# A change to a kernel

A Trainium2 kernel in raw Bass. Each change is traced through the code before it is run; then its result is given, and at the end why.

## The inputs

From the reference program:

~~~python
kernel_name = 'mk_lm_tower_d2_tok_ids768_r4_55d991'
~~~

The reference program's inputs, by name, type and shape:

~~~text
x: int32 [32, 128]
mask_BS_i1_0: int32 [32, 128]
L0_tok_tok_w: float32 [30522, 192]
L0_tok_pos_w: float32 [128, 192]
L0_tok_type_w: float32 [2, 192]
L0_tok_gamma: float32 [192]
L0_tok_beta: float32 [192]
L0_attn_Wq: float32 [192, 192]
L0_attn_Wk: float32 [192, 192]
L0_attn_Wv: float32 [192, 192]
L0_ffn_phi: float32 [64, 16, 192]
L0_ffn_ln_g: float32 [64, 192]
L0_ffn_ln_b: float32 [64, 192]
L0_ffn_w1: float32 [64, 192, 384]
L0_ffn_b1: float32 [64, 384]
L0_ffn_w2: float32 [64, 384, 192]
L0_ffn_b2: float32 [64, 192]
L1_attn_w_qkv: float32 [576, 192]
L1_attn_w_proj: float32 [192, 192]
L1_attn_b_proj: float32 [192]
L1_ffn_router_w: float32 [192, 8]
L1_ffn_w1: float32 [8, 192, 768]
L1_ffn_b1: float32 [8, 768]
L1_ffn_w2: float32 [8, 768, 192]
L1_ffn_b2: float32 [8, 192]
~~~

## The kernel

This version passes the check below. Parts that the changes do not touch are left out, as marked.

~~~python
from contextlib import ExitStack
import concourse.bass as bass
from concourse import mybir
import numpy as np
F32 = mybir.dt.float32
F32R = mybir.dt.float32r
I32 = mybir.dt.int32
ALU = mybir.AluOpType
ACT = mybir.ActivationFunctionType
AX_X = mybir.AxisListType.X
ds = bass.ds
P = 128
NB = 32
D = 192
DR = D - P
GB = 4
NG = NB // GB
NE0 = 64
SP_E = 16
NS = NE0 * SP_E
NC = NS // P
# ... lines 22 to 26 left out
CAP = P * NB // NE1
# ... lines 28 to 48 left out
        last = pe.transpose(main[:, j * P:(j + 1) * P], main_of(rows, j), ident[:])
    last.then_inc(turned, 1)
    for i in range(2):
        last = pe.transpose(rest[:, i * P:(i + 1) * P], rest_of(rows, i), ident[:])
# ... lines 53 to 63 left out
        last = pe.matmul(out, w, m, start=n == 0, stop=n == len(pairs) - 1, **kw)
# ... lines 65 to 101 left out
def tower_program(nc, ins, out):
    with ExitStack() as ctx:
        al = Alloc(nc, ctx)
        T = {}
        T["ident"] = al.sb("ident", [P, P])
        T["h_wide"] = al.sb("h_all_and_logits", [P, NB, D + NE1])
# ... lines 108 to 112 left out
        T["xs"] = nc.dram_tensor("slot_sums", [NS, NB, 1 + D], F32, kind="Internal").ap()
        T["lg"] = nc.dram_tensor("slot_logits", [NB, P, NC, P], F32, kind="Internal").ap()
        T["nm_rows"] = nc.dram_tensor("token_neg_max_rows", [NB, P], F32, kind="Internal").ap()
        T["nm"] = al.sb("token_neg_max", [P, NB])
        T["ys"] = nc.dram_tensor("slot_outputs", [NS, NB, D], F32, kind="Internal").ap()
# ... lines 118 to 122 left out
        with ExitStack() as c1:
            small = ExpertLoads(Alloc(nc, c1), al, "e0", NE0, H0, T["xs"].rearrange("s b d -> (s b) d"),
                                ins["w1_0"], ins["b1_0"], ins["w2_0"], (ins["ln_g"], ins["ln_b"]))
            with ExitStack() as c2:
# ... lines 127 to 131 left out
                for n, shape in (("M", [P, 2, D]), ("Wv", [P, 2, D]),
                                 ("causal", [P, P]), ("pos0", [P, D]), ("dtype", [P, D]),
                                 ("maskf", [P, NB]), ("gamma", [P, D]), ("beta", [P, D]),
                                 ("phiT0", [P, NS]), ("phiT1", [P, NS])):
                    T[n] = a2.sb(n, shape)
                T["ids"] = a2.sb("ids", [P, NB], I32)
                T["phi_norm"] = a2.sb("phi_norm", [P, 2, SP_E])
                tower_sems = tower_phase(nc, ins, T, small)
            with ExitStack() as c3:
                early = CombineLoads(Alloc(nc, c3), al, T, ins)
                expert_phase(nc, T, "e0", small, T["ys"].rearrange("s b d -> (s b) d"), ins["b2_0"], ACT.Gelu, al,
                             then=early)
                tower_sems.free_sems()
                with ExitStack() as c4:
                    large = ExpertLoads(Alloc(nc, c4), al, "e1", NE1, H1, T["xm"], ins["w1_1"], ins["b1_1"],
                                        ins["w2_1"], slots=early.slots)
                    large.xf, large.xhi, large.xlo, large.xst = small.xf, small.xhi, small.xlo, small.xst
                    combine_phase(nc, ins, T, out_rows, early, large, al)
# ... lines 150 to 233 left out
        past(pe, self.x_taken, 2 * u)
        turn_blocks(pe, banks[0], banks[1], self.rows[u], ident, self.turned)
    def first_take(self, act, banks):
        act.wait_ge(self.small_in, 16 * 7)
        for k, c in enumerate((4 * P, 2 * P)):
            act.wait_ge(self.turned, k + 1)
            act.activation(self.xf[:, k, 0:c], banks[k][:, 0:c], ACT.Identity, bias=self.lnb[:, k, 0:1],
                           scale=self.lng[:, k, 0:1]).then_inc(self.x_taken, 1)
    def first_round(self, act):
        act.wait_ge(self.x_taken, 2)
        act.activation(self.xhi[0][:, 0, :], self.xf[:, 0, :], ACT.Copy)
        round_rest(act, self.xst[0], self.xf[:, 1, 0:2 * P]).then_inc(self.x_hi_ready, 1)
    def first_w1_hi(self, dve):
        dve.wait_ge(self.w1_in[0], 48)
        dve.tensor_copy(self.w1hi[0][:], self.w1raw[0][:]).then_inc(self.w1_hi_ready, 1)
    def first_w1_lo(self, dve):
        dve.wait_ge(self.w1_hi_ready, 1)
        dve.tensor_tensor(self.w1lo[0][:], self.w1raw[0][:], self.w1hi[0][:].bitcast(F32), ALU.subtract
                          ).then_inc(self.w1_split, 1)
    def first_split(self, dve):
        dve.wait_ge(self.x_hi_ready, 1)
        dve.tensor_tensor(self.xlo[0][:], self.xf[:, 0, :], self.xhi[0][:, 0, :].bitcast(F32), ALU.subtract)
        less_rounded(dve, self.xst[0], self.xf[:, 1, 0:2 * P]).then_inc(self.x_split, 1)
    def second_take(self, dve, banks):
        dve.wait_ge(self.small_in, 16 * 7)
        wait_apart(dve, self.x_split, 1)
        for k, c in enumerate((4 * P, 2 * P)):
            dve.wait_ge(self.turned, 2 + k + 1)
            dve.tensor_scalar(self.xf[:, k, 0:c], banks[k][:, 0:c], self.lng[:, k, 1:2], self.lnb[:, k, 1:2],
                              ALU.mult, ALU.add).then_inc(self.x_taken, 1)
    def load_first_weights(self, sp):
        self.load_small(sp)
        for u in range(2):
            self.load_w1(sp, u, u)
            self.load_w2(sp, u, u)
class CombineLoads:
    def __init__(self, sb_of, sem_of, T, ins):
        sb, sem = sb_of.sb, sem_of.sem
        self.T, self.ins = T, ins
        self.lg = [sb(f"slot_logits{u}", [P, NC, P]) for u in range(2)]
        self.nmb = [sb(f"token_neg_max_rows{u}", [P, P]) for u in range(2)]
        self.Wraw, self.R = sb("Wqkv", [P, 2, 3 * D]), sb("router", [P, 2, NE1])
        self.Whi, self.Wlo = [sb(f"Wqkv_and_router_{n}", [P, 2, 3 * D + NE1], F32R) for n in ("hi", "lo")]
        self.WpT, self.R_in, self.WpT_in = sb("WprojT_two_parts", [P, 2, 2 * P]), sem("router_in"), sem("WprojT_in")
        self.cos, self.sin = sb("rope_cos", [P, 2 * D]), sb("rope_sin", [P, 2 * D])
        self.rank, self.numbers = sb("rank", [P, NE1]), sb("token_numbers", [P, NB])
        self.cT = sb("combineT", [P, NC, P])
        self.W_in, self.tables_in, self.router_in = sem("qkv_weights_in"), sem("attn1_tables_in"), sem("rank_in")
        self.lg_in = [sem(f"slot_logits_in{u}") for u in range(2)]
        self.W_hi_ready, self.W_split = sem("W_hi_ready"), sem("W_split")
        self.C_ready, self.C_exp = sem("C_ready"), sem("C_exp")
        self.Wp = sb("Wproj_and_router_two_parts", [P, 2, D + NE1])
        self.slots = [sb(f"slot_outputs_then_w1_part{k}", [P, NC * (D + 1)]) for k in range(2)]
        self.ysb = [w[:].rearrange("p (c d) -> p c d", c=NC) for w in self.slots]
        self.ys_in, self.ones_set = [sem(f"slot_out_in{u}") for u in range(2)], sem("ones_set")
        self.ys_last_in = [sem(f"last_slots_out_in{u}") for u in range(2)]
    def load_logits(self, sp, b):
        sp.dma_start(self.lg[b % 2][:], self.T["lg"][b]).then_inc(self.lg_in[b % 2], 16)
        sp.dma_start(self.nmb[b % 2][:], self.T["nm_rows"][b, :].partition_broadcast(P)).then_inc(self.lg_in[b % 2], 16)
    def load_outputs(self, sp, b, chunks, done):
        ys = self.T["ys"][:, b, :].rearrange("(c p) d -> p c d", p=P)
        sp.dma_start(self.ysb[b % 2][:, chunks, 0:D], ys[:, chunks, :]).then_inc(done[b % 2], 16)
    def first_outputs(self, sp, stored):
        for u in range(2):
# ... lines 298 to 308 stand in the diff
        for k, rows in ((0, slice(0, P)), (1, slice(0, DR)), (1, slice(DR, P))):
            sp.dma_start(self.Wraw[rows, k, :], ins["Wqkv"][0:P] if k == 0 else ins["Wqkv"][P:D]).then_inc(self.W_in, 16)
        for u in range(3):
            sp.wait_ge(self.T["kept_stored"][u], 16 * ((NG * NC // 2 + 2 - u) // 3))
        sp.wait_ge(self.T["nm_stored"], 16)
        for b in range(2):
            self.load_logits(sp, b)
        self.first_outputs(sp, stored)
        sp.dma_start(self.cos[:], ins["cos"]).then_inc(self.tables_in, 16)
        sp.dma_start(self.sin[:], ins["sin"]).then_inc(self.tables_in, 16)
        sp.dma_start(self.Wp[:, :, 0:D], ins["Wproj"]).then_inc(self.tables_in, 16)
        sp.dma_start(self.WpT[:, 0, :], ins["WprojT"][0:P]).then_inc(self.WpT_in, 16)
        sp.dma_start(self.WpT[0:DR, 1, :], ins["WprojT"][P:D]).then_inc(self.WpT_in, 16)
        for c, rows, of in ((0, slice(0, P), slice(0, P)), (1, slice(0, DR), slice(P, D)), (1, slice(DR, P), slice(P, D))):
            sp.dma_start(self.R[rows, c, :], ins["router"][of]).then_inc(self.R_in, 16)
        sp.dma_start(self.rank[:], ins["rank"].partition_broadcast(P)).then_inc(self.router_in, 16)
        sp.dma_start(self.numbers[:], ins["numbers"]).then_inc(self.router_in, 16)
    def scalar(self, act):
        act.wait_ge(self.W_in, 48)
        act.activation(self.Whi[:, :, 0:3 * D], self.Wraw[:], ACT.Copy).then_inc(self.W_hi_ready, 1)
        act.wait_ge(self.C_ready, 1)
        act.activation(self.cT[:], self.lg[0][:], ACT.Exp).then_inc(self.C_exp, 1)
    def gpsimd(self, pool):
        for u in range(2):
            pool.memset(self.ysb[u][:, :, D:], 1.0).then_inc(self.ones_set, 1)
    def vector(self, dve):
        dve.wait_ge(self.lg_in[0], 32)
        dve.tensor_tensor(self.lg[0][:], self.lg[0][:], self.nmb[0][:].unsqueeze(1).broadcast_to([P, NC, P]), ALU.add
                          ).then_inc(self.C_ready, 1)
        dve.wait_ge(self.W_hi_ready, 1)
        dve.tensor_tensor(self.Wlo[:, :, 0:3 * D], self.Wraw[:], self.Whi[:, :, 0:3 * D].bitcast(F32), ALU.subtract
                          ).then_inc(self.W_split, 1)
def tower_phase(nc, ins, T, small):
    with ExitStack() as ctx:
        al = Alloc(nc, ctx)
        sb, sem = al.sb, lambda n: al.sem(f"tower_{n}")
        bank, ident, h, half = T["bank"], T["ident"], T["h"], T["half"]
        ids = T["ids"]
        maski, type0, type1 = sb("maski", [P, NB], I32), sb("type0", [P, D]), sb("type1", [P, D])
        WqT0, WqT1 = sb("WqT0", [P, D + DR]), sb("WqT1", [DR, D + DR])
        Mhi, Mlo = sb("M_hi", [P, 2, P], F32R), sb("M_lo", [P, 2, P], F32R)
        M_rest = sb("M_rest_hi_and_lo", [P, 2, 2 * DR], F32R)
        Wvhi, Wvlo = sb("Wv_hi", [P, 2, D], F32R), sb("Wv_lo", [P, 2, D], F32R)
        M_hi_ready, M_split, Wv_hi_ready, Wv_split = sem("M_hi_ready"), sem("M_split"), sem("Wv_hi_ready"), sem("Wv_split")
        WkT0, WkT1 = sb("WkT0", [P, D]), sb("WkT1", [DR, D])
        half16 = sb("minus_half16", [P, SP_E])
        q_repeated = sem("q_columns_repeated")
        ids_in, tables_in, qk_in, wv_in, phi_in = (sem(n) for n in (
            "ids_in", "tables_in", "qk_in", "wv_in", "phi_in"))
        gathered = [sem(f"rows_gathered{g}") for g in range(NG)]
        consts, zeroed, qk_product, M_ready = sem("pool_constants"), sem("zeroed"), sem("qk_product"), sem("M_ready")
        phi_squares, phi_powed = sem("phi_squares"), sem("phi_powed")
        phi_scaled, phi_hi_ready, phi_ready = sem("phi_scaled"), sem("phi_hi_ready"), sem("phi_ready")
        vector_steps = sem("vector_steps")
        typed, xn = sb("typed", [P, GB, D]), small.rows_wide[0]
        st6, mv = sb("ln_stats", [P, GB, 6]), sb("ln_mean_var", [P, GB, 2])
        ve, rs = sb("ln_var_eps", [P, GB]), sb("ln_rstd", [P, GB])
        evar, erstd, xn_ready = sem("emb_var_ready"), sem("emb_rstd_ready"), sem("xn_ready")
        xT_done, xT_took = sem("xT_product"), sem("xT_took")
        xT = small.xf
        xThi, xTlo = small.xhi[0], small.xlo[0]
        xTboth, xT_hi_ready, xT_split = small.xst[0], sem("xT_hi_ready"), sem("xT_split")
        qT0, qT1 = sb("qT0", [P, GB * P]), sb("qT1_two_parts", [P, GB * P])
        v = sb("v", [P, GB, D])
# ... lines 373 to 387 left out
        stage = sb("slot_stage", [P, 3, GB, 1 + D])
# ... lines 389 to 391 left out
        stored = T["sums_stored"]
# ... lines 393 to 398 left out
        nm_rows = sb("token_max_rows", [NB, P])
# ... lines 400 to 407 left out
        def run_maxes(n):
            return n // NC * (NC - 1) + n % NC
        def kept_columns(n):
            return kept[:, n // 2 % 3, :, n % 2, :]
        def each_slot(slot):
            def group(g):
                return g if 0 <= g < NG else None
            def column(n):
                return n if 0 <= n < NG * NC else None
            for t in range(NG + 3):
                for s in range(NC):
                    n = (t - 3) * NC + s + 3
                    slot(t, s, group(t), group(t - 1), group(t - 2), column(n), column(n - 1), column(n - 2),
                         group(t - 4))
        with nc.Block() as block:
            @block.sync
            def _(sp):
# ... lines 425 to 442 left out
                def slot(t, s, e, a, x, n0, n1, n2, f):
                    if n0 is not None and n0 % 2:
                        g, c = divmod(n0 - 1, NC)
# ... lines 446 to 448 left out
                    if n2 is not None:
                        g, c = divmod(n2, NC)
                        sp.wait_ge(stage_ready, n2 + 1)
                        sp.dma_start(T["xs"][c * P:(c + 1) * P, g * GB:(g + 1) * GB, :],
                                     stage[:, n2 % 3, :, :]).then_inc(stored[n2 % 3], 16)
                    if t == LAST and s == 0:
                        for g in range(NG - 3, NG):
                            sp.wait_ge(stored[g * NC % 3], 16 * (g * NC // 3 + 1))
# ... lines 457 to 510 left out
            def _(dve):
# ... lines 512 to 595 left out
                def slot_input(x, s):
# ... lines 597 to 599 left out
                    if s == 1:
                        dve.wait_ge(xrstd, x + 1)
                        past(dve, sums_done, NC * (x - 2))
                        xx = x3[x % 3]
                        for j in range(GB):
                            places = ((slice(1, 1 + D), slice(0, D)),) if j % 2 == 0 else (
                                (slice(DR, D), slice(0, P)), (slice(0, DR), slice(P, D)))
# ... lines 607 to 617 left out
                def running_max(n):
                    d, c = divmod(n, NC)
# ... lines 620 to 635 left out
                def phi_normed(k):
                    dve.wait_ge(phi_powed, k + 1)
                    phi = T[f"phiT{k}"][:].rearrange("d (n p) -> d n p", p=SP_E)
                    dve.tensor_tensor(phi, phi, T["phi_norm"][:, k:k + 1, :].broadcast_to([P, NE0, SP_E]),
# ... lines 640 to 706 left out
                dve.memset(zero[:, :, 1:2], float(NB * P)).then_inc(zeroed, 1)
# ... lines 708 to 714 left out
            def _(act):
# ... lines 716 to 735 left out
                def evict(e_before, e, a, x, s):
# ... lines 737 to 748 left out
                    if s == 3 and x is not None:
                        past(act, logits, NC * (x - 1))
                        take(x3T_done, 2 * x + 1, T["x_hi"][x % 2][:], b5, x_hi_took)
                    if s == 4 and x is not None:
                        past(act, logits, NC * (x - 1))
# ... lines 754 to 762 left out
                def exps(n):
                    act.wait_ge(col_max, n + 1)
                    past(act, turned, n - 1)
                    for j in range(GB):
                        js = slice(j * P, (j + 1) * P)
# ... lines 768 to 780 left out
                def take_sums(n):
                    act.wait_ge(sums_done, n + 1)
                    past(act, stored[n % 3], 16 * (n // 3))
                    act.activation(stage[:, n % 3, :, :].rearrange("p (k j) d -> p k j d", k=2), U,
# ... lines 785 to 811 left out
                act.activation(nm_rows[:], b5[0:NB, 0:P], ACT.Copy).then_inc(nm_rows_ready, 1)
            @block.tensor
            def _(pe):
# ... lines 815 to 847 left out
                def scores(a):
                    pe.wait_ge(q_took, 2 * a + 2)
                    for j in range(GB):
                        c = slice(j * P, (j + 1) * P)
                        last = matmuls(pe, b7[:, c], [(qT0[:, c], xT[:, 0, c]), (qT1[:, c], xT[:, 1, c])])
                    last.then_inc(score_done, 1)
                def values(a, k):
# ... lines 855 to 858 left out
                    for j in range(2):
                        js = slice((2 * k + j) * P, (2 * k + j + 1) * P)
# ... lines 861 to 870 left out
                def attend(a, k):
                    pe.wait_ge(pT_took, a + 1)
                    for j in range(2):
                        js = slice((2 * k + j) * P, (2 * k + j + 1) * P)
# ... lines 875 to 887 left out
                def turn_max(f):
                    pe.wait_ge(run_max_ready, (f + 1) * (NC - 1))
                    pe.wait_ge(xT_took, 2 * min(f + 4, NG))
                    for j in range(GB):
                        js = slice(j * P, (j + 1) * P)
                        last = pe.transpose(b5[:, js], run_max[:, f % 2, js], ident[:])
                    last.then_inc(mT_done, 1)
                def logits_of(n):
                    d, c = divmod(n, NC)
# ... lines 897 to 902 left out
                    cs = slice(c * P, (c + 1) * P)
# ... lines 904 to 907 left out
                def turn_weights(n):
                    pe.wait_ge(exped, n + 1)
                    past(pe, disp_ready, n)
                    for j in range(GB):
                        js = slice(j * P, (j + 1) * P)
                        last = pe.transpose(b1[:, js], ls[:, n % 2, js], ident[:])
                    last.then_inc(turned, 1)
                def slot_sums(n):
                    pe.wait_ge(disp_ready, n + 1)
                    past(pe, stage_ready, n)
                    for j in range(GB):
                        last = pe.matmul(U[:, j // 2, j % 2, :], disp[:, n % 2, j * P:(j + 1) * P],
                                         x3[n // NC % 3][:, j, 0:1 + D], start=True, stop=True)
# ... lines 921 to 956 left out
                pe.transpose(b5[0:NB, 0:P], T["nm"][:], ident[:]).then_inc(nm_turned, 1)
                keep_busy(pe, T, bank[:, 6, :], 6)
        return al
def past(eng, sem, value, wait=None):
# ... lines 961 to 965 left out
def expert_phase(nc, T, name, L, dst, b2, act_fn, sem_of, routed_to=None, then=None):
# ... lines 967 to 970 left out
    with ExitStack() as ctx:
# ... lines 972 to 987 left out
        stage = [sb(f"stage{u}", [P, 4, D]) for u in range(2)]
        ysum = [sb(f"ysum{u}", [P, 4, D]) for u in range(2)] if routed else stage
# ... lines 990 to 993 left out
            turned, x_taken, x_hi_ready, x_split = L.turned, L.x_taken, L.x_hi_ready, L.x_split
        hf, loaded = sb("h_full", [P, MT, 512]), sb("table_loaded", [P, 1])
        rows_in, w1_in, w2_in, small_in = L.rows_in, L.w1_in, L.w2_in, L.small_in
        b2_in, stored = [sem(f"b2_in{u}") for u in range(2)], [sem(f"stored{u}") for u in range(2)]
        w1_hi_ready, w1_split = L.w1_hi_ready, L.w1_split
        act_steps = sem("act_steps")
        w1_done, w2_done = sem("w1_product"), sem("w2_product")
        acted, y_added = sem("acted"), sem("y_added")
        if routed:
            tags = [sb(f"tags{u}", [P, 4, TAG]) for u in range(2)]
            numbers = [sb(f"token_numbers{u}", [P, 4, 1], I32) for u in range(2)]
            tags_in, gated = [sem(f"tags_in{u}") for u in range(2)], sem("gated")
        def f32(ap):
            return ap.bitcast(F32)
        def hbank(u, m):
            return bank[:, 2 + (u * MT + m) % 2, :]
        def in_quarters(n):
            return routed and isinstance(n, int) and n == n_exp - 1
        def quarter(j):
            return bank[:, 4 + j, 0:D]
        def ybank(u):
            return bank[:, 4 + 2 * u:6 + 2 * u, 0:2 * D]
        def each_pair(eng, turn):
            turn(0)
            with eng.Fori(1, turns - 2) as i:
                turn(i)
            turn(turns - 2)
            turn(turns - 1)
        with nc.Block() as block:
            @block.sync
            def _(sp):
                def load_rows(n, u):
                    if ln is not None:
                        past(sp, normed, n - 1)
                        L.load_sums(sp, n, u)
                        return
                    past(sp, turned, 2 * (n - 1))
                    L.load_rows(sp, n, u)
                def load_w1(n, u):
                    past(sp, w1_split, n - 1)
                    L.load_w1(sp, n, u)
                def load_w2(n, u):
                    past(sp, w2_done, halves * (n - 1))
                    L.load_w2(sp, n, u)
                def turn(i):
                    for u in range(2):
                        n = i * 2 + u
                        if ln is not None and (not isinstance(n, int) or n + 4 < n_exp):
                            load_rows(n + 4, u)
                        if not isinstance(n, int) or n + 3 < n_exp:
                            load_w1(n + 3, 1 - u)
                        if ln is None and (not isinstance(n, int) or n + 4 < n_exp):
                            load_rows(n + 4, u)
                        if not isinstance(n, int) or n + 2 < n_exp:
                            load_w2(n + 2, u)
                if routed:
                    load_rows(2, 0)
                load_w1(2, 0)
                if routed:
                    load_rows(3, 1)
                if not routed:
                    for k in range(3):
                        sp.wait_ge(T["sums_stored"][k], 16 * ((NG * NC + 2 - k) // 3))
                    sp.wait_ge(T["xm_filled"], 16 * NE1 * CAP // (4 * P))
# ... lines 1058 to 1063 stand in the diff
            if ln is not None:
                @block.gpsimd
                def _(pool):
                    def turn(i):
                        for u in range(2):
                            n = i * 2 + u
                            pool.wait_ge(var_ready, n + 1)
                            past(pool, normed, n - 1)
                            pool.tensor_tensor(rs[u][:], ve[u][:], half[:], ALU.pow).then_inc(rstd_ready, 1)
                    with pool.Fori(1, turns - 1) as i:
                        turn(i)
                    turn(turns - 1)
                    then.gpsimd(pool)
            if routed:
                @block.gpsimd
                def _(pool):
                    def turn(i):
                        for u in range(2):
                            n = i * 2 + u
                            for j in range(4):
                                if in_quarters(n):
                                    wait_apart(pool, gated, 2 * n + j + 1)
                                elif j % 2 == 0:
                                    wait_apart(pool, gated, 2 * n + j // 2 + 1)
                                pool.indirect_dma_start(
                                    out=routed_to,
                                    out_offset=bass.IndirectOffsetOnAxis(ap=numbers[u][:, j, :], axis=0),
                                    in_=ysum[u][:, j, :], in_offset=None, bounds_check=NB * P - 1,
                                    oob_is_err=False, compute_op=ALU.add).then_inc(stored[u], 16)
                    each_pair(pool, turn)
            @block.tensor
            def _(pe):
                def turn_rows(n, u):
                    if ln is not None:
                        pe.wait_ge(normed, n + 1)
                    else:
                        pe.wait_ge(rows_in[u], 48 * (n // 2 + 1) if isinstance(n, int) else (n - u) * 24 + 48)
                    if routed:
                        past(pe, x_split, n)
                    else:
                        past(pe, x_taken, 2 * n)
                    turn_blocks(pe, bank[:, 0, :], bank[:, 1, :], rows[u], ident, turned)
                def turn(i):
                    for u in range(2):
                        n = i * 2 + u
                        begun = 2 if routed and isinstance(n, int) and n == 0 else 0
                        pe.wait_ge(w1_split, n + 1)
                        if begun:
                            pe.wait_ge(x_hi_ready, 1)
                            for m in range(begun):
                                ms = slice(m * P, (m + 1) * P)
                                pe.matmul(hbank(u, m), w1hi[u][:, 0, ms], xhi[u][:, 0, :], start=True, stop=False)
                                pe.matmul(hbank(u, m), w1lo[u][:, 0, ms], xhi[u][:, 0, :], start=False, stop=False)
                        pe.wait_ge(x_split, n + 1)
                        for m in range(begun):
                            ms = slice(m * P, (m + 1) * P)
                            pe.matmul(hbank(u, m), w1hi[u][:, 0, ms], xlo[u][:], start=False, stop=False)
                            pe.matmul(hbank(u, m), w1hi[u][:, 1, ms], xst[u][:], start=False, stop=False)
                            pe.matmul(hbank(u, m), w1lo[u][:, 1, ms], xst[u][:], start=False, stop=True
                                      ).then_inc(w1_done, 1)
                        if begun:
                            turn_rows(1, 1)
                        for m in range(begun, MT):
                            past(pe, acted, n * MT + m - 1)
                            ms = slice(m * P, (m + 1) * P)
# ... lines 1129 to 1136 left out
                        past(pe, y_added, halves * (n if in_quarters(n) else n - 1))
                        for j in range(4):
                            js = slice(j * P, (j + 1) * P)
# ... lines 1140 to 1157 left out
            def _(act):
# ... lines 1159 to 1190 left out
                def send(n, u):
                    if routed:
                        past(act, gated, 2 * (n - 1))
                        parts = 4 if in_quarters(n) else 2
                        for k in range(parts):
                            js = slice(k * 4 // parts, (k + 1) * 4 // parts)
                            act.wait_ge(y_added, 2 * n + k + 1)
                            act.activation(stage[u][:, js, :], ysum[u][:, js, :], act_fn).then_inc(act_steps, 1)
                    else:
                        act.wait_ge(y_added, n + 1)
                        act.dma_start(dst[ds(n * 512, 512), :].rearrange("(p j) d -> p j d", j=4),
                                      stage[u][:]).then_inc(stored[u], 16)
# ... lines 1203 to 1235 left out
                if then is not None:
                    then.scalar(act)
                send(n_exp - 1, 1)
            @block.vector
            def _(dve):
# ... lines 1241 to 1273 left out
                def turn(i):
                    for u in range(2):
# ... lines 1276 to 1288 left out
                        if then is not None and isinstance(n, int) and n == n_exp - 1:
                            then.vector(dve)
                        dve.wait_ge(b2_in[u], 16 * (i + 1))
                        past(dve, stored[u], (64 if routed else 16) * i)
                        y_out = ysum[u][:].rearrange("p (a c) d -> p a c d", a=2)
                        y_in = ybank(u).rearrange("p a (c d) -> p a c d", c=2)
                        if in_quarters(n):
                            dve.wait_ge(tags_in[u], 16 * (i + 1))
                            dve.tensor_copy(numbers[u][:], tags[u][:, :, 1:2])
                            for j in range(4):
                                dve.wait_ge(w2_done, 2 * n + j + 1)
                                dve.tensor_tensor(ysum[u][:, j, :], quarter(j), b2s[u][:], ALU.add
                                                  ).then_inc(y_added, 1)
                                dve.wait_ge(act_steps, 2 * n + j + 1)
                                dve.tensor_scalar(ysum[u][:, j, :], stage[u][:, j, :], tags[u][:, j, 0:1], None, ALU.mult
                                                  ).then_inc(gated, 1)
                            continue
                        for k in range(halves):
                            part = slice(k * (2 // halves), (k + 1) * (2 // halves))
                            dve.wait_ge(w2_done, halves * n + k + 1)
                            dve.tensor_tensor(y_out[:, part], y_in[:, part], b2s[u][:].unsqueeze(1).unsqueeze(1)
                                              .broadcast_to([P, 2 // halves, 2, D]), ALU.add).then_inc(y_added, 1)
                def gate(n, u, i):
                    dve.wait_ge(tags_in[u], 16 * (i + 1))
                    dve.tensor_copy(numbers[u][:], tags[u][:, :, 1:2])
                    for k in range(2):
                        js = slice(2 * k, 2 * k + 2)
                        dve.wait_ge(act_steps, 2 * n + k + 1)
                        dve.tensor_tensor(ysum[u][:, js, :], stage[u][:, js, :],
# ... lines 1318 to 1321 left out
def combine_phase(nc, ins, T, out, early, large, sem_of):
    with ExitStack() as ctx:
# ... lines 1324 to 1326 left out
        lg, nmb, cT, Whi, Wlo = early.lg, early.nmb, early.cT, early.Whi, early.Wlo
        cos, sin, rank, numbers = early.cos, early.sin, early.rank, early.numbers
        ysb = early.ysb
        cinv = sb("row_inv", [P, 1])
        st6, mv = sb("ln45_stats", [P, 2, 6]), sb("ln45_mean_var", [P, 2, 2])
        ve, rs4, rs5 = sb("ln45_var_eps", [P, 2]), sb("ln4_rstd", [P, 1]), sb("ln5_rstd", [P, 4])
        std4, plus_half = sb("ln4_std", [P, 4]), sb("plus_half", [P, 1])
        Rc, minus_mean = sb("router_centred", [P, 2, NE1]), -1.0 / D
        x4 = sb("x4", [P, D + DR])
        x4hi, x4lo, x4both = sb("x4T_hi", [P, 2 * P], F32R), sb("x4T_lo", [P, P], F32R), sb("x4T_hi_over_lo", [P, P], F32R)
        Wp = early.Wp
        straight, crossed = sb("rope_straight", [P, 2 * D]), sb("rope_crossed", [P, 2 * D])
        qk = sb("qk_padded", [P, 2 * NH, 2 * HD])
        vs = [sb(f"v_by_head{u}", [P, NH, 2 * HD]) for u in range(2)]
        kqT = sb("headsT_kq", [P, 2, 3 * P])
        nmx = sb("head_neg_max", [P, 4, 3])
        pr = sb("probs", [P, 4, 3, P])
        pT = sb("probsT1", [P, 4, 3, P])
        esum, einv = sb("head_exp_sum", [P, 4, 3]), sb("head_inv", [P, 4, 3])
        einv_wide, oT = sb("head_inv_wide", [P, 2, P]), sb("oT", [P, 2 * P])
        einvT = sb("head_invT", [P, 2 * P])
        x5 = [sb(f"x5_rows{k}", [P, 2, TAG + D]) for k in range(3)]
        upto, ones = sb("upto", [P, P]), sb("ones", [P, P])
        limit, so_far_wide = sb("expert_limit", [P, NE1]), sb("counted_so_far", [P, P])
        nlm, lx = sb("router_neg_max", [P, 2]), sb("router_less_max", [P, 2, NE1])
        lex, lsum = sb("router_exp", [P, 2, NE1]), sb("router_sum", [P, 2])
        ranked, first = sb("ranked", [P, 2, NE1]), sb("first", [P, 2])
        onehot_wide, over = sb("onehot", [P, P]), sb("over_limit", [P, 2, NE1])
        onehot, so_far = [w[:, 0:2 * NE1].rearrange("p (j e) -> p j e", e=NE1) for w in (onehot_wide, so_far_wide)]
        rows8, row_f = sb("row_by_expert", [P, 2, NE1]), sb("row_of_token", [P, 2])
        to_i = [sb(f"to_i{k}", [P, 2], I32) for k in range(3)]
        tables_in, router_in, lg_in = early.tables_in, early.router_in, early.lg_in
        ys_in = early.ys_in
        out_stored, steps = sem("out_stored"), sem("combine_vector_steps")
        scattered = [sem(f"scattered{k}") for k in range(3)]
        S = {n: sem(n) for n in (
            "values_padded", "padded", "pool_tables", "Y_done",
            "h2_ready", "ln4_var", "ln4_rstd", "ln5_var", "ln5_rstd", "x4_ready", "x4T_done", "x4_hi_ready", "x4_split",
            "qk_done", "v_done", "v_took", "rope_ready", "qkT_done", "qk_took",
            "S_done", "head_max", "S_exp", "pT_done", "pT_took", "o_ready", "einv_ready", "head_out_done", "einvT_done", "einvT_took",
            "p_done", "h3_ready", "logits_read", "ln4_std", "ones_table", "half_set", "R_summed", "R_centred", "R_hi_ready",
            "R_split", "WpR_done", "WpR_took", "lex_summed",
            "router_exped", "chosen", "counted", "counts_read", "placed", "numbered")}
        S.update(ones_set=early.ones_set, W_split=early.W_split, C_ready=early.C_ready, C_exp=early.C_exp)
        head_out, head_inv = bank[:, 1, 0:2 * P], bank[:, 3, 2 * P:4 * P]
        x4T = bank[:, 0, 2 * P:4 * P]
        projected = bank[:, 1, 0:D + NE1]
        R_sums, WpR = bank[:, 5, 0:NE1], bank[:, 6, 0:2 * NE1].rearrange("p (g e) -> p g e", e=NE1)
        counts_out = bank[:, 7, 0:2 * NE1].rearrange("p (j e) -> p j e", e=NE1)
        NPAIR = NB // 2
        def combine_weights(b):
            return lg[1][:] if b == 1 else cT[:]
        def each_turn(turn):
            def batch(b):
                return b if 0 <= b < NB else None
            def pair(first_turn, t):
                k, odd = divmod(t - first_turn, 2)
                return k if odd == 0 and 0 <= k < NPAIR else None
            for t in range(NB + 5):
                turn(t, t % 2, batch(t + 1), batch(t), batch(t - 1), batch(t - 2), batch(t - 3),
                     pair(4, t), pair(5, t), pair(6, t))
        with nc.Block() as block:
            @block.sync
            def _(sp):
                def load_logits(b):
                    past(sp, S["C_exp"], b - 1)
                    if b == 3:
                        sp.wait_ge(S["Y_done"], 2)
                    early.load_logits(sp, b)
# ... lines 1396 to 1402 stand in the diff
                    if t + 2 < NB:
                        load_logits(t + 2)
                    if t == NB - 4:
                        large.load_first_weights(sp)
                    if 0 <= t - 4 < NB:
                        sp.wait_ge(S["h3_ready"], t - 3)
                        sp.dma_start(out[(t - 4) * P:(t - 3) * P, :], h[:, t - 4, :]).then_inc(out_stored, 16)
                each_turn(turn)
                for k in range(3):
                    sp.wait_ge(scattered[k], 32 * ((NPAIR + 2 - k) // 3))
                large.load_rows(sp, 0, 0)
                sp.wait_ge(out_stored, 16 * NB)
            @block.gpsimd
            def _(pool):
                pool.memset(ones[:], 1.0).then_inc(S["ones_table"], 1)
                pool.memset(plus_half[:], 0.5).then_inc(S["half_set"], 1)
                pool.memset(qk[:], 0.0).then_inc(S["padded"], 1)
                for u in range(2):
                    pool.memset(vs[u][:], 0.0).then_inc(S["values_padded"], 1)
                def scatter(w, j):
                    pool.indirect_dma_start(
                        out=T["xm"], out_offset=bass.IndirectOffsetOnAxis(ap=to_i[w % 3][:, j:j + 1], axis=0),
                        in_=x5[w % 3][:, j, :], in_offset=None, bounds_check=NE1 * CAP - 1,
                        oob_is_err=False).then_inc(scattered[w % 3], 16)
                def powers4(y):
                    pool.wait_ge(S["ln4_var"], y + 1)
                    pool.tensor_tensor(rs4[:], ve[:, 0:1], half[:, 0:1], ALU.pow).then_inc(S["ln4_rstd"], 1)
                    if y == 0:
                        pool.wait_ge(S["half_set"], 1)
                    past(pool, S["v_took"], y - 3)
                    pool.tensor_tensor(std4[:, y % 4:y % 4 + 1], ve[:, 0:1], plus_half[:], ALU.pow
                                       ).then_inc(S["ln4_std"], 1)
                def rsqrt5(p):
                    pool.wait_ge(S["ln5_var"], p + 1)
                    past(pool, S["router_exped"], p // 2 - 1)
                    pool.tensor_tensor(rs5[:, p % 4:p % 4 + 1], ve[:, 1:2], half[:, 0:1], ALU.pow
                                       ).then_inc(S["ln5_rstd"], 1)
                def turn(t, u, n, y, q, a, p, r, z, w):
                    if w is not None:
                        pool.wait_ge(S["placed"], w + 1)
                        pool.wait_ge(S["numbered"], w + 1)
                        scatter(w, 0)
                    if y is not None:
                        powers4(y)
                    if p is not None:
                        rsqrt5(p)
                    if w is not None:
                        scatter(w, 1)
                    if t == 1:
                        pool.memset(upto[:], 1.0).then_inc(S["pool_tables"], 1)
                        pool.wait_ge(S["pool_tables"], 1)
                        pool.affine_select(out=upto[:], in_=upto[:], compare_op=ALU.is_ge, fill=0.0, base=0,
                                           pattern=[[1, P]], channel_multiplier=-1).then_inc(S["pool_tables"], 1)
                    if z is not None:
                        if z == 0:
                            pool.wait_ge(router_in, 32)
                        past(pool, scattered[z % 3], 32 * (z // 3))
                        pool.tensor_copy(x5[z % 3][:, :, 1:2], numbers[:, 2 * z:2 * z + 2].unsqueeze(2)
                                         ).then_inc(S["numbered"], 1)
                each_turn(turn)
            @block.tensor
            def _(pe):
                def sum_router():
                    pe.wait_ge(early.R_in, 48)
                    pe.wait_ge(S["ones_table"], 1)
                    matmuls(pe, R_sums, [(ones[:], early.R[:, 0, :]), (ones[0:DR], early.R[0:DR, 1, :])]
                            ).then_inc(S["R_summed"], 1)
                def project_router():
                    pe.wait_ge(early.WpT_in, 32)
                    pe.wait_ge(S["R_centred"], 1)
                    for g in range(2):
                        gs = slice(g * P, (g + 1) * P)
                        last = matmuls(pe, WpR[:, g, :], [(early.WpT[:, 0, gs], Rc[:, 0, :]),
                                                          (early.WpT[0:DR, 1, gs], Rc[0:DR, 1, :])])
                    last.then_inc(S["WpR_done"], 1)
                def outputs_of(y, u):
                    pe.wait_ge(ys_in[u], 16 * (y // 2 + 1))
                    pe.wait_ge(S["C_exp"], y + 1)
                    past(pe, S["h2_ready"], y)
                    if y > 1:
                        pe.wait_ge(S["x4_split"], y)
# ... lines 1484 to 1490 stand in the diff
                def heads_of(o, c, done):
                    matmuls(pe, o, [
                        (x4hi[:, 0:P], Whi[:, 0, c]), (x4hi[:, 0:P], Wlo[:, 0, c]), (x4lo[:], Whi[:, 0, c]),
                        (x4both[:], Whi[:, 1, c]), (x4both[:], Wlo[:, 1, c])]).then_inc(S[done], 1)
                def turn(t, u, n, y, q, a, p, r, z, w):
                    if t > NB:
                        keep_busy(pe, T, bank[:, 0, :], 2 if t == NB + 2 else 6)
                    if y is not None:
                        if y == 0:
                            keep_busy(pe, T, bank[:, 6, :], 2)
                            pe.wait_ge(S["ones_set"], 2)
                            outputs_of(0, 0)
                            sum_router()
                            outputs_of(1, 1)
                        elif y > 1:
                            outputs_of(y, u)
                    if q is not None:
                        if q == 0:
                            project_router()
                            pe.wait_ge(S["W_split"], 1)
                        pe.wait_ge(S["x4_split"], q + 1)
                        past(pe, S["qk_took"], q)
                        heads_of(bank[:, 2, 0:2 * D], slice(0, 2 * D), "qk_done")
                    if p is not None:
                        if p == 0:
                            pe.wait_ge(tables_in, 48)
                            pe.wait_ge(S["WpR_took"], 1)
                        pe.wait_ge(S["o_ready"], p + 1)
                        matmuls(pe, projected, [(oT[:, g * P:(g + 1) * P], Wp[:, g, :]) for g in range(2)]
                                ).then_inc(S["p_done"], 1)
                    if a is not None:
                        for k in range(3):
                            pe.wait_ge(S["S_exp"], 4 * a + 2 + k)
                            for m in range(4):
                                s, g = divmod(k * 4 + m, 3)
                                last = pe.transpose(bank[:, 4 + k, m * P:(m + 1) * P], pr[:, s, g, :], ident[:])
                            last.then_inc(S["pT_done"], 1)
                    if z is not None:
                        pe.wait_ge(S["S_exp"], 4 * (NB if a is None else a + 1))
                        past(pe, S["counts_read"], z)
                        if z == 0:
                            pe.wait_ge(S["pool_tables"], 2)
                        pe.wait_ge(S["chosen"], z + 1)
                        matmuls(pe, bank[:, 7, 0:P], [(upto[:], onehot_wide[:]), (ones[:], so_far_wide[:])]
                                ).then_inc(S["counted"], 1)
                    if q is not None:
                        if q == 0:
                            keep_busy(pe, T, bank[:, 4, :], 6)
                        pe.wait_ge(S["rope_ready"], q + 1)
                        for k in (0, 1):
                            if k == 1:
                                past(pe, S["h3_ready"], q - 1)
                            for g in range(3):
                                last = pe.transpose(
                                    bank[:, 2 - k, g * P:(g + 1) * P],
                                    qk[:, k * NH + 4 * g:k * NH + 4 * g + 4, :].rearrange("p a d -> p (a d)"),
                                    ident[:])
                        last.then_inc(S["qkT_done"], 1)
                    if q is not None:
                        past(pe, S["v_took"], q)
                        if q == 0:
                            pe.wait_ge(S["R_split"], 1)
                            pe.wait_ge(S["WpR_took"], 1)
                        heads_of(bank[:, 3, 0:D + NE1], slice(2 * D, 3 * D + NE1), "v_done")
# ... lines 1555 to 1559 left out
                    if a is not None:
                        past(pe, S["v_took"], min(a + 1, NB))
# ... lines 1562 to 1566 left out
                    if q is not None:
# ... lines 1568 to 1572 left out
                        for g in range(3):
                            gs = slice(g * P, (g + 1) * P)
                            for s in range(4):
                                rows = slice(32 * s, 32 * s + HD)
# ... lines 1577 to 1580 left out
                    if a is not None:
                        past(pe, S["qk_took"], min(t, NB))
# ... lines 1583 to 1585 left out
                        if t > NB:
# ... lines 1587 to 1597 left out
            def _(act):
# ... lines 1599 to 1626 left out
                def turn(t, u, n, y, q, a, p, r, z, w):
# ... lines 1628 to 1636 left out
                    if z is not None and t != NB + 1:
# ... lines 1638 to 1658 left out
                    if a is not None:
                        past(act, S["v_done"], min(a + 2, NB))
# ... lines 1661 to 1663 left out
                    if z is not None and t == NB + 1:
                        exp_logits(z)
                    if t == NB + 1:
# ... lines 1667 to 1673 left out
            def _(dve):
                st = Steps(dve, steps)
                def less_max(b, chunks=slice(0, NC)):
# ... lines 1677 to 1680 left out
                    if chunks.stop == NC:
# ... lines 1682 to 1689 left out
                def centre_router():
                    dve.wait_ge(S["R_summed"], 1)
                    dve.wait_ge(early.R_in, 48)
                    dve.scalar_tensor_tensor(Rc[:], R_sums.unsqueeze(1).broadcast_to([P, 2, NE1]), minus_mean, early.R[:],
# ... lines 1694 to 1718 left out
                def turn(t, u, n, y, q, a, p, r, z, w):
# ... lines 1720 to 1757 left out
                    if n is not None and t >= 2:
                        less_max(n, slice(0, NC // 2))
# ... lines 1760 to 1839 left out
                    if n is not None and t >= 1:
                        less_max(n, slice(0 if t == 1 else NC // 2, NC))
# ... lines 1842 to 1858 left out
                    if t == NB + 4:
# ... lines 1860 to 1866 left out
def host_layout(inputs):
    a = {k: np.asarray(v) for k, v in inputs.items()}
    return {
# ... lines 1870 to 1877 left out
        "numbers": np.ascontiguousarray(np.arange(NB * P, dtype=np.float32).reshape(NB, P).T),
# ... lines 1879 to 1902 left out
def kernel(**inputs):
# ... lines 1904 to 1907 left out
    ins = {n: nc.dram_tensor(f"in_{n}", v.shape, mybir.dt.from_np(v.dtype), kind="ExternalInput").ap()
           for n, v in arrays.items()}
    out = nc.dram_tensor("out", (NB, P, D), F32, kind="ExternalOutput").ap()
# ... lines 1911 to 1913 left out
~~~

## The check

Each version is built for the chip and then run in the instruction-level simulator with its race detector on. The run must end, and the outputs must be finite and agree with the reference within bounds. A version can fail by a data race, a semaphore race, a deadlock, NaN or inf, wrong values, a read of memory that it has not written, or a refusal by the build. The simulator fills memory that was never written with NaN and refuses most reads of bytes that still belong to an earlier tile.

## Change 1, to the kernel above

~~~diff
--- before.py
+++ after.py
@@ -298,11 +298,16 @@
             sp.wait_ge(stored[u], 16 * (NE0 - NE0 // NC) // 2)
         for b in range(2):
             self.load_outputs(sp, b, slice(0, NC - 1), self.ys_in)
-    def last_outputs(self, sp):
+    def last_outputs(self, sp, stored, y_added, stage):
+        own = P - P // (NE0 // NC)
+        last = (NC - 1) * P
         for u in range(2):
-            sp.wait_ge(self.stored[u], 16 * NE0 // 2)
+            sp.wait_ge(stored[u], 16 * (NE0 // 2 - u))
         for b in range(2):
-            self.load_outputs(sp, b, slice(NC - 1, NC), self.ys_last_in)
+            sp.dma_start(self.ysb[b][0:own, NC - 1, 0:D], self.T["ys"][last:last + own, b, :]).then_inc(self.ys_last_in[b], 16)
+        sp.wait_ge(y_added, NE0)
+        for b in range(2):
+            sp.dma_start(self.ysb[b][own:P, NC - 1, 0:D], stage[0:P:NB // 4, b, :]).then_inc(self.ys_last_in[b], 16)
     def sync(self, sp, stored):
         ins = self.ins
         self.stored = stored
@@ -1058,6 +1063,7 @@
                 each_pair(sp, turn)
                 if then is not None:
                     then.sync(sp, stored)
+                    then.last_outputs(sp, stored, y_added, stage[1])
                 if routed:
                     for u in range(2):
                         sp.wait_ge(stored[u], 64 * turns)
@@ -1396,7 +1402,8 @@
                 def load_outputs(b):
                     past(sp, S["Y_done"], b - 1)
                     early.load_outputs(sp, b, slice(0, NC), ys_in)
-                early.last_outputs(sp)
+                for u in range(2):
+                    sp.wait_ge(early.stored[u], 16 * NE0 // 2)
                 def turn(t, u, n, y, q, a, p, r, z, w):
                     if 2 <= t + 1 < NB:
                         load_outputs(t + 1)
@@ -1484,7 +1491,7 @@
                     for c in range(NC):
                         if y < 2 and c == NC - 1:
                             keep_busy(pe, T, bank[:, 6, :], 6 if y == 0 else 0)
-                            pe.wait_ge(early.ys_last_in[u], 16)
+                            pe.wait_ge(early.ys_last_in[u], 32)
                         last = pe.matmul(bank[:, 0, 0:D + 1], combine_weights(y)[:, c, :], ysb[u][:, c, :],
                                          start=c == 0, stop=c == NC - 1)
                     last.then_inc(S["Y_done"], 1)
~~~

### Trace

1. The diff, hunk by hunk.
 - `CombineLoads.last_outputs` gains `stored, y_added, stage`. It touches DRAM `T["ys"]`, chunk 7 of `ysb[0]` and `ysb[1]`, `stage[1]`, and the semaphores `stored`, `y_added` and `ys_last_in`. Each chunk-7 load becomes two DMAs.
 - The call moves to the end of `expert_phase`'s sync stream, after `then.sync`.
 - `combine_phase` sync keeps only two waits, `early.stored[u] >= 16 * NE0 // 2` = 512.
 - `outputs_of` on the tensor engine waits for `ys_last_in[u] >= 32` instead of 16.

2. Index arithmetic of the DRAM part. NE0 = 64 and NC = 8, so `own = 128 - 128 // 8` = 112 and `last = 7 * 128` = 896. The DRAM source is slots 896..1007, going to partitions 0..111 of chunk 7. The old load put slot 896 + p in partition p of that chunk, so the mapping is the same. Source and destination are both [112, 192].

3. Does `stage[0:P:NB // 4, b, :]` hold slots 1008..1023 for batch b? The store is `dst[ds(n * 512, 512), :].rearrange("(p j) d -> p j d", j=4)`. Row 512n + 4p + j equals 32s + b. For n = 63 this gives s = 1008 + p // 8 and b = 4(p % 8) + j. Batches 0 and 1 therefore have p % 8 = 0 and j = b. Step 8 yields p = 0, 8, ..., 120, which is 16 partitions for slots 1008..1023 in order, and the destination is partitions 112..127. Trip p = 64 gives slot 1016, partition 120, as required. Outputs are finished in this buffer: `ysum` is `stage` when not routed, and the store sends the same bytes.

4. Legality of the new operands. The partition step of 8 is in dim 0 and the later dim stays inside the row. The Trainium skill's DMA rules warn about partition steps in non-leading dims, which is absent here. The compute-engine rule on a one-row step is not about this DMA. Dtypes are F32 on both sides, so no cast is asked of the SP queue. Last dims are contiguous, 768 bytes. No new space is allocated.

5. Waits for the DRAM part. Even experts 0..62 number 32, so `stored[0]` needs 512; the code asks 16 * 32. Odd experts 1..61 number 31, so `stored[1]` needs 496; the code asks 16 * (32 - 1). The last chunk before expert 63 needs experts 56..62, all covered. Could increments of store 63 fill in for store 61 on `stored[1]`? The vector engine runs `past(dve, stored[u], ... 16 * i)` with i = 31 before the add of n = 63, hence `stored[1] >= 496` precedes `y_added` = 64, which precedes store 63. The ambiguity cannot arise.

6. May store 63 be writing DRAM while the 112-row loads read? It writes rows from 1008 * 32 upward, whereas the reads end within slot 1007. The two sets of bytes are disjoint.

7. Read of `stage[1]`. The non-routed add ends in `.then_inc(y_added, 1)`, and `send` waits `n + 1`, so there is one increment per expert. Value 64 means that the write for n = 63 finished. `sp.wait_ge(y_added, NE0)` is placed before both SBUF reads. The ACT store reads the same bytes concurrently, which is read against read. n = 63 is the last turn of the Block, so no later add rewrites `stage[1]` there.

8. Deadlock question: does SP now withhold something that expert 63 needs? `then.sync` has already issued logits and weights, on which `then.vector` and `then.scalar` wait. All printed weight loads of the turns precede it too. Expert 63's add waits for `b2_in[1]` and `w2_done`; the `b2` load is in a left-out line, but the new waits come at the end of the printed non-routed SP work. ACT runs `then.scalar` and then `send(n_exp - 1, 1)`; its C_ready comes from the vector engine before that engine's last add. Nothing in this chain waits on `ys_last_in`, and SP can finish.

9. Destination hazards. `then.gpsimd` memsets column `D:` of `ysb`, while the new DMAs write `0:D`. `first_outputs` writes chunks 0..6. The four new transfers cover partitions 0..111 and 112..127 of chunk 7, with no overlap. The tile is allocated in `early`, which outlives the phase.

10. `ys_last_in[u]`: two DMAs each add 16, total 32. The tensor engine waits for 32 at c == 7 for y = 0 and y = 1 alone. A partial count of either DMA cannot reach 32, so both have landed. The next overwrite of `ysb[0]`, for batch 2, follows `past(sp, S["Y_done"], 1)`, which follows that matmul group.

11. Later reads of `ys`. Batch 2 in the combine reads all eight chunks, including slots 1008..1023. SP first waits for 512 on both `early.stored`, and 16 * 32 = 512 includes store 63. `self.stored = stored` is still set in `sync`. The order holds for every batch from 2 on.

12. Lifetime of `stage[1]`. The tile seems to belong to the inner stack of `expert_phase`, and its bytes can be handed out again. Before the change, `Y_done` of batch 0 implied that SP had seen `stored[1] = 512`. Now the tensor path for batches 0 and 1 does not imply completion of store 63, nor does batch 0 imply the end of the b = 1 SBUF read. Would a combine write in turns 0 or 1 hit these bytes? The first allocations after release are those of `large`, made in `c4` before `combine_phase`'s own. Its weights are first loaded at `t == NB - 4` = 28, behind SP's 512 waits and behind `Y_done` of batch 1. A combine tile would have to lie beyond `large` to meet `stage[1]`. The constructor and the tiles allocated before `stage` are in left-out lines, so the offset cannot be formed.

13. The size of `large` gives some indication. A part of its first-layer weights fits one of the `slots` of 8 * 193 = 1544 words, suggesting a hidden width of 768 (1536 words). Rounded halves of one such weight alone would be about 12 KiB, before second-layer weights and rows. One stage tile is 3 KiB. Also, the passing code's combine memsets of `ones`, `qk` and `vs` are not visibly ordered after store 63, so it is consistent with `stage[1]` lying below the combine's own tiles. This is evidence, not proof.

14. Weighing. Indices, counts, SP progress and DRAM order agree. The riskiest new access is the SBUF-to-SBUF read of `stage[1]`, ordered after its writer by `sp.wait_ge(y_added, NE0)` and before its consumer by the wait for 32. The remaining risk is a data race over released stage bytes in the first two combine turns, which no printed line shows. The version is expected to pass.

Verdict before the run: it passes the check (chance of passing: 77 in 100).

### Result

The version passed the check.

## Why change 1 passed

A near version failed with a data race:

~~~text
RaceCondition: Single-core race (core 0)
READ(slot_outputs) without proper synchronization with prior op WRITE(slot_outputs) that updates e0_stored1 to 512, but this READ only waited on e0_stored1 >= 496. Both are SDMA packets (numbered per (queue, engine) ring, over the whole run, in the order their producers registered them): prior is packets on HWDGE queue of Activation (qActDynamicHW) engines 0,1,2,3,4,5,6,7,8,9,10,11,12,13,14,15 (#133 on engine 0); current is packets on HWDGE queue of SP (qSPDynamicHW) engines 0,1,2,3,4,5,6,7,8,9,10,11,12,13,14,15 (#468 on engine 0): different DMA queues, and nothing but a waited semaphore order [cut]
[cut]
~~~

From that version to this one:

~~~diff
--- before.py
+++ after.py
@@ -1403,4 +1403,6 @@
                     past(sp, S["Y_done"], b - 1)
                     early.load_outputs(sp, b, slice(0, NC), ys_in)
+                for u in range(2):
+                    sp.wait_ge(early.stored[u], 16 * NE0 // 2)
                 def turn(t, u, n, y, q, a, p, r, z, w):
                     if 2 <= t + 1 < NB:
~~~

The easiest place to break is the DRAM read of the last expert's slots. SP now fetches slots 1008..1023 for batches 0 and 1 from `stage[1]`, so `last_outputs` waits only for `16 * (NE0 // 2 - u)`: 512 on `stored[0]` and 496 on `stored[1]`. That covers the DRAM read of slots 896..1007, because store 63 writes from row 63 * 512 = 1008 * 32.

Batch 2 is different. At t = 1, `early.load_outputs(sp, b, slice(0, NC), ys_in)` reads all eight chunks of `ys`, slots 1008..1023 included. `sp.wait_ge(early.stored[u], 16 * NE0 // 2)` raises the wait to 512 before the first turn.

The near version lacks just those two lines. Its message names a read of `slot_outputs` that waited only on `e0_stored1 >= 496` against the write that takes it to 512. The message says that different DMA queues are ordered only by a waited semaphore, and the Trainium skill's DMA page likewise gives the completion semaphore as the ordering.

The SBUF read is held by `sp.wait_ge(y_added, NE0)`, since each non-routed expert adds one, and its consumer by `pe.wait_ge(early.ys_last_in[u], 32)`, two transfers of 16.

On a chip. No chip run of this version is shown, and a pass in the simulator leaves that open.

The trace in hindsight. The forecast was right. Step 11 decided it: the retained 512 waits cover every batch from 2 on, and the near version's run fails exactly without them. Steps 5 and 6 rightly found 496 enough for the 112-row reads. 

Step 12's doubt about the released bytes of `stage[1]` rested on left-out allocations, and step 13 on a guessed hidden width. The pass shows that no race was flagged there, but not which layout or barrier prevents it. Step 8 left the `b2` load unseen; the completed run settles that there is no deadlock. The meaning of `past`, used in steps 5 and 10, also lies in left-out lines.

To carry over. When part of a DRAM reload is replaced by a direct SBUF read and its store wait is lowered, check that every later read of the full DRAM range still waits for the last store's full count.
